# A change to a kernel

A Trainium2 kernel in raw Bass. Each change is traced through the code before it is run; then its result is given, and at the end why.

## The inputs

From the reference program:

~~~python
kernel_name = 'mk_conv_preact_d1_conv_nhwc768_9e1717'
_drawn_inputs = setup_inputs
def setup_inputs(seed: int = 0):
    np.random.seed(seed)
    _w = jnp.asarray
    def _rec_inputs():
        import jax
        import jax.numpy as jnp
        _gk = jax.random.key(seed)
        x = -0.0001538 + 1 * jax.random.normal(jax.random.fold_in(_gk, 1), (8, 32, 32, 768), jnp.float32)
        return x
    x = _rec_inputs()
    def _L0_conv_setup():
        import jax, jax.numpy as jnp
        import numpy as np
        B, Hs, Ws, DIM = (8, 32, 32, 768)
        NH, HD = (12, 64)
        def get_rel_pos(size, rel_pos):
            coords = jnp.arange(size)[:, None] - jnp.arange(size)[None, :] + (size - 1)
            return rel_pos[coords]
        key = jax.random.key(seed)
        ks = jax.random.split(key, 7)
        inv = 1.0 / np.sqrt(DIM)
        return {'x': jax.random.normal(ks[0], (B, Hs, Ws, DIM), jnp.float32), 'qkv_w': jax.random.normal(ks[1], (3 * DIM, DIM), jnp.float32) * inv, 'qkv_b': jax.random.normal(ks[2], (3 * DIM,), jnp.float32) * 0.02, 'proj_w': jax.random.normal(ks[3], (DIM, DIM), jnp.float32) * inv, 'proj_b': jax.random.normal(ks[4], (DIM,), jnp.float32) * 0.02, 'rel_pos_h': jax.random.normal(ks[5], (2 * Hs - 1, HD), jnp.float32) * 0.02, 'rel_pos_w': jax.random.normal(ks[6], (2 * Ws - 1, HD), jnp.float32) * 0.02}
    _L0_conv_all = _L0_conv_setup()
    _L0_conv_in = {k: v for k, v in _L0_conv_all.items() if k in ('qkv_w', 'qkv_b', 'proj_w', 'proj_b', 'rel_pos_h', 'rel_pos_w', )}
    del _L0_conv_all
    return {
        "x": x,
        "L0_conv_qkv_w": _L0_conv_in["qkv_w"],
        "L0_conv_qkv_b": _L0_conv_in["qkv_b"],
        "L0_conv_proj_w": _L0_conv_in["proj_w"],
        "L0_conv_proj_b": _L0_conv_in["proj_b"],
        "L0_conv_rel_pos_h": _L0_conv_in["rel_pos_h"],
        "L0_conv_rel_pos_w": _L0_conv_in["rel_pos_w"],
    }
def setup_inputs(seed=0):
    import zlib
    import numpy as np
    out = dict(_drawn_inputs(seed))
    spreads = {}
    factors = {'L0_conv_qkv_b': 2.739,
     'L0_conv_proj_b': 2.841,
     'L0_conv_rel_pos_h': 3.294,
     'L0_conv_rel_pos_w': 2.838}
    for name, (base, spread) in spreads.items():
        noise = np.random.default_rng([zlib.crc32(name.encode()), seed]).standard_normal(out[name].shape)
        drawn = base * np.exp(spread * noise) if base else spread * noise
        out[name] = jnp.asarray(drawn.astype(out[name].dtype))
    for name, factor in factors.items():
        out[name] = (out[name] * factor).astype(out[name].dtype)
    return out
~~~

## The kernel

This version passes the check below. Parts that the changes do not touch are left out, as marked.

~~~python
from contextlib import ExitStack
import numpy as np
import concourse.bass as bass
from concourse import mybir
F32 = mybir.dt.float32
F32R = mybir.dt.float32r
ACT = mybir.ActivationFunctionType
ALU = mybir.AluOpType
AX_X = mybir.AxisListType.X
P = 128
B, HS, WS, C = 8, 32, 32, 768
T = HS * WS
HALF = T // 2
QUAD = P // 4
NH, D = 12, 64
NPAIR = NH // 2
NIT = B * NPAIR
CB = C // P
KB = T // P
# ... lines 20 to 24 left out
def positive(value):
    return not isinstance(value, int) or value > 0
def words(ap):
    return ap.bitcast(F32)
def project_qkv(nc, x_t, w_t, bias_cols, group_mean, qk_hi, qk_lo, v_rows):
    QK = 2 * CB
    VN = C // 2
    VG = 2 * (HALF // P)
    NG = QK + VG
    BANKS, SLOTS = 5, 4
    with ExitStack() as ctx:
        sb = lambda name, shape, dt: ctx.enter_context(nc.sbuf_tensor(name, shape, dt))
        sem = lambda name: ctx.enter_context(nc.semaphore(name))
# ... lines 38 to 58 left out
        ps = ctx.enter_context(nc.psum_tensor("ps_qkv", [P, BANKS, HALF], F32))
# ... lines 60 to 63 left out
        w_hi_done = sem("w_hi_done")
# ... lines 65 to 84 left out
        def _(sp):
# ... lines 86 to 101 left out
            def image(i, last):
                for h in range(2):
# ... lines 104 to 117 left out
                    for g in range(VG):
                        sp.wait_ge(v_out, VG + n * VG + g + 1)
                        kb, c = h * (HALF // P) + g // 2, g % 2
                        dst = v_rows[i, c * (NPAIR // 2):(c + 1) * (NPAIR // 2), :, kb, :].rearrange("j p d -> p j d")
# ... lines 122 to 130 left out
        def _(act):
# ... lines 132 to 175 left out
        def _(pool):
# ... lines 177 to 180 left out
        def _(dve):
# ... lines 182 to 188 left out
            def statistics(i):
                base = 1 + i * STEPS
                first = isinstance(i, int) and i == 0
# ... lines 192 to 224 left out
            def image(i, last):
                normalise(2 * i + 1, 1, i)
                for h in range(2):
# ... lines 228 to 230 left out
                    for g in range(QK):
                        s = g % SLOTS
                        first = isinstance(n, int) and n == 0
# ... lines 234 to 256 left out
        def _(pe):
# ... lines 258 to 260 left out
            def image(i, last):
                for h in range(2):
                    n = 2 * i + h
                    pe.wait_ge(x_lo_done, n + 1)
                    for g in range(NG):
# ... lines 266 to 269 left out
                        else:
                            before = g - BANKS - QK if g >= BANKS else g - BANKS
                            pe.wait_ge(v_out, VG + n * VG + before + 1)
                        if g < QK:
                            out = ps[:, g % BANKS, :]
                            cols = slice(g * P, (g + 1) * P)
# ... lines 276 to 280 left out
                        else:
# ... lines 282 to 284 left out
                            cols = slice(2 * C + c * VN, 2 * C + (c + 1) * VN)
                            for k in range(CB):
                                a = [(x_hi, w_hi), (x_hi, w_lo), (x_lo, w_hi)]
                                for j, (x, w) in enumerate(a):
                                    last_mm = nc.tensor.matmul(out, x[:, h, k, toks], w[:, k, cols],
                                                               start=(k == 0 and j == 0), stop=(k == CB - 1 and j == 2))
                        last_mm.then_inc(group_done, 1)
                        first = isinstance(n, int) and n == 0
                        if h == 0 and not last and g == (QK + 5 if first else QK - 2):
                            group_average(gmean_ps, part_mean, moments[:, :], i + 1)
                        if h == 0 and not last and g == (QK + 7 if first else QK + 2):
# ... lines 296 to 298 left out
            group_average(gvar_ps, part_var, spread[:, 0:2], 0)
            pe.wait_ge(q_lo_done, 3)
            image(0, False)
# ... lines 302 to 315 stand in the diff
        sem = lambda name: ctx.enter_context(nc.semaphore(name))
        two = lambda name, shape, dt: [sb(f"{name}{i}", shape, dt) for i in range(2)]
        q_pair = [sb(f"q_pair{i}", [P, 2, T], F32R) for i in range(3)]
        k_crossed = two("k_crossed", [P, 2, T], F32R)
        q_biased = two("q_biased", [P, 2, T], F32R)
        k_biased = two("k_biased", [P, 2, T], F32R)
        q_max, k_max = ([shared[:, (2 * a + s) * 2 * T:(2 * a + s + 1) * 2 * T].rearrange("p (e t) -> p e t", e=2)
                         for s in range(2)] for a in range(2))
        q_local = two("q_local", [P, NVAR, HALF], F32R)
        k_local = sb("k_local", [P, 2 * P], F32R)
        v = two("v", [P, KB, P], F32)
        table_hi = sb("table_hi", [P, P], F32R)
# ... lines 328 to 333 stand in the diff
        den = sb("den", [P, HALF], F32)
        den_cols = sb("den_cols", [P, 2 * T // P], F32)
        rec_cols = sb("rec_cols", [P, 2 * T // P], F32)
        rec = sb("rec", [P, T], F32)
        o = sb("o", [P, T], F32)
        ones = sb("ones", [P, D], F32)
# ... lines 340 to 342 left out
        mx_t = sb("mx_t", [2 * KB, P], F32R)
        ps_s = pb("ps_s", [P, 2, T])
        ps_o = pb("ps_o", [P, T])
# ... lines 346 to 357 stand in the diff
        w_hi_done, w_lo_done = sem("w_hi_done2"), sem("w_lo_done")
        k_copied, q_copied = sem("k_copied"), sem("q_copied")
        tile_done, max_done, max_ready, max_t_ps, max_t_done = (
            sem(n) for n in ("tile_done", "max_done", "max_ready", "max_t_ps", "max_t_done"))
        wp_in = [sem(f"wp_in{i}") for i in range(4)]
        wp_hi_done, wp_lo_done = sem("wp_hi_done"), sem("wp_lo_done")
        s_done, exp_done, pv_done = sem("s_done"), sem("exp_done"), sem("pv_done")
        sums = [sem("sum0"), sem("sum1")]
        den_done, den_out, rec_small, raw_out, o_done = (
            sem(n) for n in ("den_done", "den_out", "rec_small", "raw_out", "o_done"))
        block = ctx.enter_context(nc.Block())
        SCORES = 2 * KB
# ... lines 370 to 390 stand in the diff
            for n in range(3):
                pair(n, n)
            with engine.Fori(0, NIT // 6 - 1) as j:
                for i in range(6):
                    pair(6 * j + 3 + i, (3 + i) % 6)
            for n in range(NIT - 3, NIT):
                pair(n, n % 6)
        def last_in_bank(bank, t):
            return max((i for i in range(t) if BANK[i] == bank), default=None)
        def offs_bank(n, c):
# ... lines 401 to 408 stand in the diff
        def _(sp):
            both = lambda src, n: src[n].rearrange("(e p) t -> p e t", e=2)
            def load_pair(n, u):
                sp.dma_start(words(q_pair[u][own[0], :, :]), both(q_hi_d, n)).then_inc(pair_in, 16)
                sp.dma_start(words(q_pair[u][own[1], :, :]), both(q_lo_d, n)).then_inc(pair_in, 16)
            def load_crossed(n, s):
                sp.dma_start(words(k_crossed[s][own[0], :, :]), both(k_lo_d, n)).then_inc(crossed_in, 16)
                sp.dma_start(words(k_crossed[s][own[1], :, :]), both(k_hi_d, n)).then_inc(crossed_in, 16)
            def load_w_high(n, s):
                sp.wait_ge(w_hi_done, 2 * (n + 1))
# ... lines 419 to 469 stand in the diff
            def load_wp(k):
                sp.dma_start(wp_slots[k % 4], proj_w_t[k * P:(k + 1) * P, :]).then_inc(wp_in[k % 4], 16)
            sp.wait_ge(memsets, 1)
            for a, table in enumerate(rel_tables):
                for e in range(2):
                    sp.dma_start(offs[own[e], 0, a * D:a * D + NREL], table).then_inc(tables_in, 16)
            load_pair(0, 0)
            load_max_operands(0, 0)
            sp.dma_start(raw[w_rows, :], one_hots[HS:]).then_inc(consts_in, 16)
            sp.dma_start(raw[top_rows, :], one_hots[0:HS]).then_inc(consts_in, 16)
            sp.dma_start(rec[w_rows, :], one_hots[HS:]).then_inc(consts_in, 16)
            sp.dma_start(rec[top_rows, :], one_hots[HS:]).then_inc(consts_in, 16)
            sp.dma_start(o[:, 0:2 * P], local_hots).then_inc(consts_in, 16)
            sp.dma_start(ident[:, :], identity).then_inc(consts_in, 16)
# ... lines 484 to 499 stand in the diff
            load_max_rows(0, 0)
            def pair(n, i):
                s = i % 2
                more = before(n, NIT - 2)
                if positive(SCORES * n):
                    sp.wait_ge(s_done, SCORES * n)
                if more:
                    load_pair(n + 2, (i + 2) % 3)
                if before(n, NIT - 1):
                    load_crossed(n + 1, 1 - s)
                    load_local(n + 1, 1 - s)
                    load_w_high(n + 1, 1 - s)
                    if positive(KB * n):
                        sp.wait_ge(pv_done, KB * n)
                    load_v(n + 1, 1 - s)
                if more:
                    sp.wait_ge(tile_done, TILES * (n + 1))
                    sp.wait_ge(k_copied, n + 1)
# ... lines 518 to 534 stand in the diff
                    for k in range(4, CB):
                        sp.wait_ge(wp_lo_done, k - 3)
                        load_wp(k)
                if before(n, NIT - 1):
                    load_max_rows(n + 1, 1 - s)
            pairs(sp, pair)
            store_o(NIT - 2)
            store_o(NIT - 1)
            sp.wait_ge(o_stored, 16 * NIT)
        @block.gpsimd
        def _(pool):
            nc.gpsimd.memset(offs[:, 0, 0:P], 0.0).then_inc(memsets, 1)
            nc.gpsimd.memset(ones[:, :], 1.0).then_inc(memsets, 1)
            nc.gpsimd.memset(mx[:, :], 0.0).then_inc(memsets, 1)
            def w_low(n, s, e):
# ... lines 550 to 556 stand in the diff
                w_low(0, 0, e)
                pool.wait_ge(w_lo_done, e + 1)
            def pair(n, i):
                if before(n, NIT - 1):
                    if positive(n):
                        for e in range(2):
                            pool.wait_ge(sums[e], (KB - 1) * n)
                    for e in range(2):
                        w_low(n + 1, 1 - i % 2, e)
                        pool.wait_ge(w_lo_done, 2 * (n + 1) + e + 1)
                for kb in range(1, KB):
                    for e in range(2):
                        pool.wait_ge(exp_done, SCORES * n + 2 * kb + e + 1)
                        if kb == 1:
                            if positive(n):
                                pool.wait_ge(den_done, n)
                            nc.gpsimd.tensor_tensor(prob_sum[:, e, :], prob[:, e, 0, :], prob[:, e, 1, :], ALU.add).then_inc(sums[e], 1)
                        else:
                            pool.wait_ge(sums[e], (KB - 1) * n + kb - 1)
                            nc.gpsimd.tensor_tensor(prob_sum[:, e, :], prob_sum[:, e, :], prob[:, e, kb % SLOTS, :],
# ... lines 577 to 579 left out
        def _(act):
            act.wait_ge(tables_in, 16 * 4)
            nc.scalar.activation(table_hi[:, :], offs[:, 0, 0:P], ACT.Identity).then_inc(table_hi_done, 1)
            act.wait_ge(tables_done, 1)
            def copy_offs(n, c):
# ... lines 585 to 594 stand in the diff
                if positive(n):
                    act.wait_ge(o_done, n)
                nc.scalar.activation(raw[:, :], ps_o[:, :], ACT.Identity).then_inc(raw_out, 1)
            def copy_k(n, s):
                act.wait_ge(max_in, MAX_IN * (n + 1))
                if positive(SCORES * (n - 1)):
                    act.wait_ge(s_done, SCORES * (n - 1))
                nc.scalar.activation(k_biased[s][own[0], :, :], words(k_max[s][own[0], :, :]), ACT.Identity).then_inc(k_copied, 1)
            def copy_q(n, s, u):
                act.wait_ge(pair_in, 32 * (n + 1))
                if positive(SCORES * (n - 1)):
# ... lines 606 to 621 stand in the diff
            for s in range(2):
                for e in range(2):
                    nc.scalar.activation(k_max[s][own[1], e, :], raw[own[1], :], ACT.Identity).then_inc(max_hots, 1)
# ... lines 625 to 627 left out
            for c in range(4):
                copy_offs(1, c)
            w_high(1, 1)
            def exp(n, kb, e):
                act.wait_ge(s_done, SCORES * n + 2 * kb + e + 1)
                if positive(KB * n + kb - SLOTS + 1):
# ... lines 634 to 636 left out
                nc.scalar.activation(prob[:, e, kb % SLOTS, :], ps_s[:, e, :], ACT.Exp).then_inc(exp_done, 1)
            def pair(n, i):
# ... lines 639 to 647 stand in the diff
                    if kb == 0 and positive(n):
# ... lines 649 to 656 stand in the diff
                        w_high(n + 2, s)
            pairs(act, pair)
            copy_output(NIT - 1)
        @block.vector
        def _(dve):
            dve.wait_ge(table_hi_done, 1)
            nc.vector.tensor_tensor(table_lo[:, :], offs[:, 0, 0:P], words(table_hi[:, :]), ALU.subtract).then_inc(tables_done, 1)
            def h_low(n, c):
                e, half, bank = c // 2, c % 2, offs_bank(n, c)
# ... lines 666 to 672 stand in the diff
                dve.wait_ge(tile_done, TILES * n + t + 1)
                if t == 0 and positive(n):
                    dve.wait_ge(max_ready, n)
                nc.vector.reduce_max(half_max[:, t:t + 1], aux[:, BANK[t] * HALF:(BANK[t] + 1) * HALF], AX_X).then_inc(max_done, 1)
            def negate_max(n):
                dve.wait_ge(max_done, TILES * (n + 1))
                if positive(n):
# ... lines 680 to 682 left out
                if positive(n):
                    dve.wait_ge(max_first_in, 16 * n)
                    dve.wait_ge(max_rest_in, 16 * (NVAR - 1) * n)
# ... lines 686 to 704 left out
            for c in range(4):
                h_low(1, c)
            for u in range(2 * KB):
                dve.wait_ge(tile_done, 2 * (u + 1))
                nc.vector.reduce_max(half_max[:, 2 * u:2 * u + 2], ps_s[:, u % 2, :].rearrange("p (h t) -> p h t", h=2),
                                     AX_X).then_inc(max_done, 2)
            dve.wait_ge(memsets, MEMSETS)
            negate_max(0)
            def pair(n, i):
                more = before(n, NIT - 2)
                last = isinstance(n, int) and n == NIT - 1
                def tiles(first, end):
                    if before(n, NIT - 1):
                        for t in range(first, end):
# ... lines 719 to 733 stand in the diff
                    negate_max(n + 1)
                if positive(n):
# ... lines 736 to 742 stand in the diff
                        dve.wait_ge(wp_hi_done, k + 1)
                        nc.vector.tensor_tensor(wp_lo[:, k, :], wp_slots[k % 4], words(wp_hi[:, k, :]),
                                                ALU.subtract).then_inc(wp_lo_done, 1)
            pairs(dve, pair)
            dve.wait_ge(den_done, NIT)
            nc.vector.reciprocal(rec[:, :], aux[:, :]).then_inc(last_rec, 1)
            dve.wait_ge(last_rec, 1)
            dve.wait_ge(raw_out, NIT)
            dve.wait_ge(o_stored, 16 * (NIT - 1))
            nc.vector.tensor_tensor(o[:, :], raw[:, :], rec[:, :], ALU.mult).then_inc(o_done, 1)
        @block.tensor
        def _(pe):
            def offsets(n, c, u):
                pe.wait_ge(pair_in, 32 * (n + 1))
                e, half, bank = c // 2, c % 2, offs_bank(n, c)
                cols, at = slice(half * HALF, (half + 1) * HALF), slice(bank * HALF, (bank + 1) * HALF)
                if isinstance(n, int) and n < 2:
                    if 4 * n + c >= 2:
# ... lines 761 to 768 stand in the diff
                e, qb, half = t // (2 * KB), t // 2 % KB, t % 2
                if t == 0:
                    pe.wait_ge(max_in, MAX_IN * (n + 1))
                    pe.wait_ge(w_hi_done, 2 * (n + 1))
                    pe.wait_ge(max_t_done, n)
# ... lines 774 to 785 stand in the diff
                mm.then_inc(tile_done, 1)
            def transpose_max(n):
                pe.wait_ge(max_ready, n + 1)
                nc.tensor.transpose(aux[:, 0:P], mx[:, :], ident[:, :]).then_inc(max_t_ps, 1)
            def local_scores(n, s, kb):
                if kb == 0:
                    pe.wait_ge(local_in, LOCAL_IN * (n + 1))
                    pe.wait_ge(max_first_in, 16 * (n + 1))
                if kb == 2:
                    pe.wait_ge(max_rest_in, 16 * (NVAR - 1) * (n + 1))
                if positive(SCORES * n + 2 * kb):
                    pe.wait_ge(exp_done, SCORES * n + 2 * kb)
                keys = slice(kb % 2 * P, (kb % 2 + 1) * P)
# ... lines 799 to 805 stand in the diff
                if kb == 0 and e == 0:
                    if j == 0:
                        pe.wait_ge(crossed_in, 32 * (n + 1))
# ... lines 809 to 815 stand in the diff
                    cols = slice(half * HALF, (half + 1) * HALF)
                    mm = nc.tensor.matmul(ps_s[:, e, cols], k[:, e, keys], q[:, e, cols], start=False, stop=(j == 1))
                if j == 1:
                    mm.then_inc(s_done, 1)
            def values(n, s, kb):
                pe.wait_ge(exp_done, SCORES * n + 2 * kb + 2)
                if kb == 0:
                    pe.wait_ge(v_in, 16 * (n + 1))
                    if positive(n):
                        pe.wait_ge(raw_out, n)
                for half in range(2):
                    for e in range(2):
                        cols = slice(half * HALF, (half + 1) * HALF)
                        mm = nc.tensor.matmul(ps_o[own[e], cols], v[s][:, kb, own[e]], prob[:, e, kb % SLOTS, cols],
# ... lines 830 to 840 stand in the diff
                    for half in range(2):
                        for e in range(2):
                            cols = slice(half * HALF, (half + 1) * HALF)
                            mm = nc.tensor.matmul(aux[own[e], cols], ones[:, :], prob_sum[:, e, cols], start=True, stop=True)
# ... lines 845 to 851 stand in the diff
            for n in range(2):
                for c in range(4):
                    offsets(n, c, n)
# ... lines 855 to 857 left out
            pe.wait_ge(max_in, MAX_IN)
            pe.wait_ge(w_hi_done, 2)
            for u in range(2 * KB):
                e, qb = u // KB, u % KB
                if u >= 2:
                    pe.wait_ge(max_done, 2 * (u - 1))
                for half in range(2):
                    cols = slice(half * HALF, (half + 1) * HALF)
                    mm = nc.tensor.matmul(ps_s[:, u % 2, cols], q_max[0][:, e, qb * P:(qb + 1) * P], k_max[0][:, e, cols],
                                          start=True, stop=True)
                mm.then_inc(tile_done, 2)
            pe.wait_ge(offs_out, 16)
            pe.wait_ge(h_lo_out, 8)
            transpose_max(0)
            pe.wait_ge(max_done, TILES)
            local_scores(0, 0, 0)
            def step(n, i, kb):
                s = i % 2
                t = FIRST_TILE[kb]
                more = before(n, NIT - 2)
                def fill(place):
                    nonlocal t
                    if before(n, NIT - 1):
                        for at, _ in TILE_AT[kb]:
# ... lines 882 to 889 stand in the diff
                scores(n, i, 0, kb, 0)
                fill(1)
# ... lines 892 to 899 left out
                elif positive(n):
                    values(n - 1, 1 - s, KB - 1)
                if kb == 1 and positive(n):
# ... lines 903 to 913 left out
def project_out(nc, x_t, o_pairs, w_hi, w_lo, v_bias_cols, bias_cols, out_t):
    with ExitStack() as ctx:
        sb = lambda name, shape, dt: ctx.enter_context(nc.sbuf_tensor(name, shape, dt))
        sem = lambda name: ctx.enter_context(nc.semaphore(name))
# ... lines 918 to 924 left out
        ps = ctx.enter_context(nc.psum_tensor("ps_y", [P, CB, HALF], F32))
# ... lines 926 to 933 left out
        def _(sp):
            def load_o(i, h):
                cols = slice(h * HALF, (h + 1) * HALF)
                sp.dma_start(o_raw[:, h], o_pairs[i].rearrange("j p t -> p j t")[:, :, cols]).then_inc(o_in[h], 16)
            def load_x(i, h):
                cols = slice(h * HALF, (h + 1) * HALF)
# ... lines 940 to 963 left out
        def _(act):
# ... lines 965 to 978 left out
        def _(dve):
# ... lines 980 to 1007 left out
        def _(pe):
            def image(i, first):
                for h in range(2):
                    n = 2 * i + h
                    pe.wait_ge(o_lo_done, n + 1)
                    for g in range(CB):
                        if not (first and h == 0):
                            pe.wait_ge(y_done, (n - 1) * CB + g + 1)
                        cols = slice(g * P, (g + 1) * P)
                        for k in range(CB):
                            for j, (w, o) in enumerate(((w_hi, o_hi), (w_hi, o_lo), (w_lo, o_hi))):
                                mm = nc.tensor.matmul(ps[:, g, :], w[:, k, cols], o[:, h, k, :],
                                                      start=(k == 0 and j == 0), stop=(k == CB - 1 and j == 2))
                        mm.then_inc(block_done, 1)
            image(0, True)
            with pe.Fori(1, B) as i:
                image(i, False)
def build(nc, io):
    scratch = lambda name, shape: nc.dram_tensor(name, shape, F32, kind="Internal").ap()
# ... lines 1027 to 1033 stand in the diff
    project_qkv(nc, io["x_t"], io["qkv_w_t"], io["qk_bias"], io["group_mean"],
                [by_image(a) for a in qk_hi], [by_image(a) for a in qk_lo],
                v_d.rearrange("(i j) p k d -> i j p k d", j=NPAIR))
    with ExitStack() as ctx:
# ... lines 1038 to 1044 stand in the diff
    q = np.arange(P) // PER_GROUP
# ... lines 1046 to 1055 stand in the diff
def kernel(x, L0_conv_qkv_w, L0_conv_qkv_b, L0_conv_proj_w, L0_conv_proj_b, L0_conv_rel_pos_h, L0_conv_rel_pos_w):
    import concourse.bacc as bacc
    from concourse.bass_utils import run_bass_kernel_spmd
    cols = lambda v: np.ascontiguousarray(np.asarray(v).reshape(-1, P).T)
    qkv_b = np.asarray(L0_conv_qkv_b)
    arrays = {
        "x_t": np.ascontiguousarray(np.asarray(x).reshape(B, T, C).transpose(0, 2, 1)),
        "qkv_w_t": np.ascontiguousarray(np.asarray(L0_conv_qkv_w).T),
        "proj_w_t": np.ascontiguousarray(np.asarray(L0_conv_proj_w).T),
# ... lines 1065 to 1071 stand in the diff
    nc = bacc.Bacc("TRN2", target_bir_lowering=False, num_devices=1)
    io = {n: nc.dram_tensor(n, a.shape, F32, kind="ExternalInput").ap() for n, a in arrays.items()}
    io["out_t"] = nc.dram_tensor("out_t", (B, C, T), F32, kind="ExternalOutput").ap()
    build(nc, io)
    result = run_bass_kernel_spmd(nc, [arrays], core_ids=[0])
    out = result.results[0]["out_t"]
    return np.ascontiguousarray(out.transpose(0, 2, 1)).reshape(B, HS, WS, C)
~~~

## The check

Each version is built for the chip and then run in the instruction-level simulator with its race detector on. The run must end, and the outputs must be finite and agree with the reference within bounds. A version can fail by a data race, a semaphore race, a deadlock, NaN or inf, wrong values, a read of memory that it has not written, or a refusal by the build. The simulator fills memory that was never written with NaN and refuses most reads of bytes that still belong to an earlier tile. The race detector takes semaphore waits and drains, with what follows from them, as order. Queue order serves between TensorE's matmuls and transposes, except in the row-tile case below; on another engine it does not order a compute instruction's write after an earlier compute instruction's read, whatever the distance. It also counts as data races, when nothing orders them, two engines on one PSUM bank and 32-partition quadrant, reads included; two matmuls from different row tiles of one tiling mode into one bank and quadrant; and two Pool instructions in which different Q7 cores both read or both write the same 16 partitions, the cores being counted from each operand's start partition. A wait on an engine's compute instruction covers its earlier compute instructions. Most reads of SBUF or PSUM bytes last written under another tensor's name are refused, padding included.

## Change 1, to the kernel above

~~~diff
--- before.py
+++ after.py
@@ -302,14 +302,13 @@
             with pe.Fori(1, B - 1) as i:
                 image(i, False)
             image(B - 1, True)
-def attend(nc, qk_hi, qk_lo, v_pairs, rel_tables, one_hots, local_hots, identity, h_scratch, w_scratch, den_scratch,
+def attend(nc, qk_hi, qk_lo, v_pairs, rel_tables, one_hots, local_hots, identity, h_scratch, h_shifted, w_scratch, den_scratch,
            rec_scratch, o_pairs, proj_w_t, shared):
     q_hi_d, k_hi_d = qk_hi
     q_lo_d, k_lo_d = qk_lo
     SLOTS = 4
     NVAR = HS // 8
     LOCAL = 17
-    HROWS = 2 * (D + HS - 1)
     with ExitStack() as ctx:
         sb = lambda name, shape, dt: ctx.enter_context(nc.sbuf_tensor(name, shape, dt))
         pb = lambda name, shape: ctx.enter_context(nc.psum_tensor(name, shape, F32))
@@ -328,6 +327,7 @@
         table_lo = sb("table_lo", [P, P], F32R)
         offs = sb("offs", [P, 2, T], F32)
         offs_low = sb("offs_low", [P, 2, T], F32)
+        by_column = lambda rows: rows.rearrange("p e t -> p (e t)").rearrange("p (w e h) -> p e h w", w=WS, e=2)
         prob = sb("prob", [P, 2, SLOTS, T], F32)
         prob_sum = sb("prob_sum", [P, 2, T], F32)
         raw = sb("raw", [P, T], F32)
@@ -346,12 +346,12 @@
         aux = pb("aux", [P, T])
         own = [slice(0, D), slice(D, P)]
         w_rows, top_rows = slice(D, D + WS), slice(D + WS, P)
-        w_raw = offs_low[w_rows, :, :]
+        offs_w, w_raw = by_column(offs[own[1], :, :]), by_column(offs_low[w_rows, :, :])
         last_rec = sem("last_rec")
         tables_in, table_hi_done, tables_done = sem("tables_in"), sem("table_hi_done"), sem("tables_done")
         consts_in, max_hots, w_hots, memsets = sem("consts_in"), sem("max_hots"), sem("w_hots"), sem("memsets")
-        pair_in, crossed_in, local_in, max_in, w_in, offs_stored, max_first_in, max_rest_in, v_in, o_stored = (
-            sem(n) for n in ("pair_in", "crossed_in", "local_in", "max_in", "w_in", "offs_stored", "max_first_in",
+        pair_in, crossed_in, local_in, max_in, w_in, h_stored, w_stored, h_shifted_done, max_first_in, max_rest_in, v_in, o_stored = (
+            sem(n) for n in ("pair_in", "crossed_in", "local_in", "max_in", "w_in", "h_stored", "w_stored", "h_shifted", "max_first_in",
                              "max_rest_in", "v_in", "o_stored"))
         den_stored, den_in, rec_stored, rec_in = (sem(n) for n in ("den_stored", "den_in", "rec_stored", "rec_in"))
         offs_done, offs_out, h_lo_out = sem("offs_done"), sem("offs_out"), sem("h_lo_out")
@@ -370,21 +370,21 @@
         TILES = 2 * 2 * KB
         TILE_AT = (((0, 0), (1, 1), (2, 0), (3, 1), (4, 0)),
                    ((0, 0), (1, 1), (3, 1)),
-                   ((0, 1), (1, 0), (2, 1), (4, 1)),
-                   ((0, 1), (1, 0), (2, 1), (4, 1)),
-                   ((0, 1), (1, 0), (2, 1), (4, 1)),
+                   ((1, 1), (3, 1)),
+                   ((0, 1), (2, 1), (4, 1)),
                    ((0, 1), (1, 0), (2, 1), (3, 0), (4, 1), (4, 0)),
-                   ((0, 0), (0, 1), (1, 0), (2, 1), (3, 0), (4, 1)),
+                   ((0, 1), (0, 0), (1, 1), (2, 0), (3, 1), (4, 0)),
+                   ((0, 1), (0, 0), (1, 1), (2, 0), (3, 1), (4, 0), (4, 1)),
                    ())
-        OFFS_STEP = (1, 2, 3, 4)
-        OFFS_PLACE = (2, 4, 4, 4)
+        OFFS_AT = ((1, 2), (2, 0), (2, 4), (3, 3))
         PER_STEP = [len(at) for at in TILE_AT]
         FIRST_TILE = [sum(PER_STEP[:kb]) for kb in range(KB + 1)]
         BANK = [bank for at in TILE_AT for _, bank in at]
         MEMSETS = 3
         LOCAL_IN = 16 * 4
         MAX_IN = 16 * 3
-        OFFS_STORED = 16 * 6
+        H_STORED = 16 * 4
+        H_SHIFTED = 16 * 4
         wp_slots = [offs[:, 0, 0:C], offs[:, 1, 0:C], offs_low[:, 0, 0:C], offs_low[:, 1, 0:C]]
         wp_hi, wp_lo = (shared[:, i * CB * C:(i + 1) * CB * C].rearrange("p (k n) -> p k n", k=CB) for i in range(2))
         def pairs(engine, pair):
@@ -401,8 +401,6 @@
             return c % 2 if isinstance(n, int) and n < 2 else 0
         def before(n, end):
             return not isinstance(n, int) or n < end
-        def by_column(ap):
-            return ap.rearrange("p (w h) -> p h w", h=HS)
         def by_row(ap):
             return ap.rearrange("p (h w) -> p h w", w=WS)
         @block.sync
@@ -419,51 +417,43 @@
                 sp.dma_start(words(q_biased[s][top_rows, :, :]), words(q_max[s][w_rows, :, :])).then_inc(w_in, 16)
             def load_v(n, s):
                 sp.dma_start(v[s][:, :, :], v_pairs[n]).then_inc(v_in, 16)
-            def store_offs(n, s, e):
+            def store_h(n, s, e):
                 sp.wait_ge(offs_out, 8 * n + 4 * (e + 1))
-                sp.dma_start(w_scratch[s, e], offs[own[1], e, :]).then_inc(offs_stored, 16)
+                sp.dma_start(h_scratch[s, e, 0], offs[own[0], e, :]).then_inc(h_stored, 16)
                 sp.wait_ge(h_lo_out, 4 * n + 2 * (e + 1))
-                for low, src in enumerate((offs, offs_low)):
-                    dst = bass.AP(h_scratch.tensor, ((2 * s + e) * HROWS + low) * T, [[2 * T, D], [2 * T + WS, HS], [1, WS]])
-                    sp.dma_start(dst, by_row(src[own[0], e, :])).then_inc(offs_stored, 16)
+                sp.dma_start(h_scratch[s, e, 1], offs_low[own[0], e, :]).then_inc(h_stored, 16)
+            def store_w(n, s):
+                sp.dma_start(w_scratch[s], offs[own[1], :, :].rearrange("p e t -> p (e t)")).then_inc(w_stored, 16)
+            def shift_h(n, s, e):
+                sp.wait_ge(h_stored, H_STORED * n + 32 * (e + 1))
+                for low in range(2):
+                    src = bass.AP(h_scratch.tensor, ((2 * s + e) * 2 + low) * D * T, [[T, HS], [T + WS, HS], [1, WS]])
+                    dst = h_shifted[s, e].rearrange("(j low) t -> low j t", low=2)[low]
+                    sp.dma_start(dst.rearrange("j (a b) -> j a b", b=WS), src).then_inc(h_shifted_done, 16)
             def load_max_operands(n, s):
                 sp.dma_start(words(q_max[s][own[0], :, :]), both(q_hi_d, n)).then_inc(max_in, 16)
                 sp.dma_start(words(k_max[s][own[0], :, :]), both(k_hi_d, n)).then_inc(max_in, 16)
             def load_h_high(n, s):
-                sp.wait_ge(offs_stored, OFFS_STORED * (n + 1))
-                src = bass.AP(h_scratch.tensor, (2 * s * HROWS + 2 * (HS - 1)) * T, [[2 * T, HS], [HROWS * T, 2], [1, T]])
+                sp.wait_ge(h_shifted_done, H_SHIFTED * (n + 1))
+                src = h_shifted[s].rearrange("e (j low) t -> low j e t", low=2)[0]
                 sp.dma_start(words(q_max[s][top_rows, :, :]), src).then_inc(max_in, 16)
             def load_w(n, s):
-                for e in range(2):
-                    src = bass.AP(w_scratch.tensor, (2 * s + e) * D * T, [[T, WS], [T + HS, WS], [1, HS]])
-                    sp.dma_start(w_raw[:, e, :].rearrange("p (a b) -> p a b", b=HS), src).then_inc(w_in, 16)
+                sp.wait_ge(w_stored, 16 * (n + 1))
+                src = bass.AP(w_scratch.tensor, s * D * 2 * T, [[2 * T, WS], [2 * T + 2 * HS, WS], [1, 2 * HS]])
+                dst = offs_low[w_rows, :, :].rearrange("p e t -> p (e t)").rearrange("p (w b) -> p w b", b=2 * HS)
+                sp.dma_start(dst, src).then_inc(w_in, 16)
             def load_local(n, s):
                 for g in range(4):
                     e, half = g // 2, g % 2
                     rows = slice(32 * g, 32 * g + LOCAL - 1)
-                    src = bass.AP(h_scratch.tensor, ((2 * s + e) * HROWS + 2 * (HS - 1)) * T + half * HALF,
-                                  [[T, LOCAL - 1], [(LOCAL - 1) * T, NVAR], [1, HALF]])
+                    src = h_shifted[s, e].rearrange("(v r) t -> r v t", v=NVAR)[:, :, half * HALF:(half + 1) * HALF]
                     sp.dma_start(words(q_local[s][rows, :, :]), src).then_inc(local_in, 16)
             def load_max_rows(n, s):
                 sp.wait_ge(max_t_done, n + 1)
                 src = words(mx_t[:, :])
-                for var in range(NVAR):
+                for var in reversed(range(NVAR)):
                     dst = words(q_local[s][LOCAL - 1:P:32, var, :]).rearrange("p (a b) -> p a b", b=P)
-                    sp.dma_start(dst, src).then_inc(max_rest_in if var else max_first_in, 16)
-            def reshape_denominators(n):
-                sp.wait_ge(den_out, n + 1)
-                sp.dma_start(den_scratch.rearrange("e (h t) -> (e h) t", h=2), den[0:P:QUAD, :]).then_inc(den_stored, 16)
-                sp.wait_ge(den_stored, 16 * (n + 1))
-                sp.dma_start(den_cols[:, :], den_scratch.rearrange("e (p j) -> (e p) j", j=2 * T // P)).then_inc(den_in, 16)
-            def spread_reciprocals(n):
-                sp.wait_ge(rec_small, n + 1)
-                sp.dma_start(rec_scratch.rearrange("e (p j) -> (e p) j", j=2 * T // P), rec_cols[:, :]).then_inc(rec_stored, 16)
-                if positive(n):
-                    sp.wait_ge(o_done, n)
-                sp.wait_ge(rec_stored, 16 * (n + 1))
-                for e in range(2):
-                    src = bass.AP(rec_scratch.tensor, e * T, [[0, D], [1, T]])
-                    sp.dma_start(rec[own[e], :], src).then_inc(rec_in, 16)
+                    sp.dma_start(dst, src).then_inc(max_first_in if var == NVAR - 1 else max_rest_in, 16)
             def store_o(n):
                 sp.wait_ge(o_done, n + 1)
                 sp.dma_start(o_pairs[n], o[:, :]).then_inc(o_stored, 16)
@@ -484,16 +474,22 @@
             sp.wait_ge(pair_in, 32)
             load_pair(1, 1)
             for e in range(2):
-                store_offs(0, 0, e)
+                store_h(0, 0, e)
+            store_w(0, 0)
+            for e in range(2):
+                shift_h(0, 0, e)
+            load_w(0, 0)
             load_h_high(0, 0)
-            load_w(0, 0)
             load_local(0, 0)
             load_crossed(0, 0)
             load_w_high(0, 0)
             load_v(0, 0)
             load_max_operands(1, 1)
             for e in range(2):
-                store_offs(1, 1, e)
+                store_h(1, 1, e)
+            store_w(1, 1)
+            for e in range(2):
+                shift_h(1, 1, e)
             load_h_high(1, 1)
             sp.wait_ge(w_lo_done, 2)
             load_w(1, 1)
@@ -518,17 +514,15 @@
                     load_max_operands(n + 2, s)
                 if positive(n - 1):
                     store_o(n - 2)
-                if positive(n):
-                    reshape_denominators(n - 1)
                 if more:
-                    store_offs(n + 2, s, 0)
-                if positive(n):
-                    spread_reciprocals(n - 1)
-                if more:
-                    store_offs(n + 2, s, 1)
-                    load_h_high(n + 2, s)
+                    store_h(n + 2, s, 0)
+                    shift_h(n + 2, s, 0)
+                    store_h(n + 2, s, 1)
+                    store_w(n + 2, s)
                     sp.wait_ge(w_lo_done, 2 * (n + 2))
                     load_w(n + 2, s)
+                    shift_h(n + 2, s, 1)
+                    load_h_high(n + 2, s)
                 if isinstance(n, int) and n == NIT - 1:
                     for k in range(4):
                         load_wp(k)
@@ -550,7 +544,7 @@
                 pool.wait_ge(w_hi_done, 2 * n + e + 1)
                 if positive(SCORES * (n - 1)):
                     pool.wait_ge(s_done, SCORES * (n - 1))
-                nc.gpsimd.tensor_tensor(by_row(q_biased[s][w_rows, e, :]), by_column(w_raw[:, e, :]),
+                nc.gpsimd.tensor_tensor(by_row(q_biased[s][w_rows, e, :]), w_raw[:, e],
                                         words(by_row(q_max[s][w_rows, e, :])), ALU.subtract).then_inc(w_lo_done, 1)
             pool.wait_ge(memsets, MEMSETS)
             for e in range(2):
@@ -585,10 +579,11 @@
                 e, half, bank = c // 2, c % 2, offs_bank(n, c)
                 act.wait_ge(offs_done, 4 * n + c + 1)
                 if half == 0 and positive(n):
-                    act.wait_ge(offs_stored, OFFS_STORED * n)
+                    act.wait_ge(h_stored, H_STORED * n)
+                    act.wait_ge(w_stored, 16 * n)
                 cols, at = slice(half * HALF, (half + 1) * HALF), slice(bank * HALF, (bank + 1) * HALF)
                 nc.scalar.activation(offs[own[0], e, cols].bitcast(F32R), aux[own[0], at], ACT.Identity).then_inc(offs_out, 1)
-                nc.scalar.activation(by_column(offs[own[1], e, :])[:, half * HS // 2:(half + 1) * HS // 2, :],
+                nc.scalar.activation(offs_w[:, e, half * HS // 2:(half + 1) * HS // 2, :],
                                      by_row(aux[own[1], at]), ACT.Identity).then_inc(offs_out, 1)
             def copy_output(n):
                 act.wait_ge(pv_done, KB * (n + 1))
@@ -606,16 +601,32 @@
                     act.wait_ge(s_done, SCORES * (n - 1))
                 nc.scalar.activation(q_biased[s][own[0], :, :], words(q_pair[u][own[0], :, :]), ACT.Identity).then_inc(q_copied, 1)
             def w_high(n, s):
-                act.wait_ge(w_in, 16 * (3 * n + 2))
+                act.wait_ge(w_in, 32 * n + 16)
                 if positive(n - 1):
                     act.wait_ge(tile_done, TILES * (n - 1))
                 for e in range(2):
-                    nc.scalar.activation(by_row(q_max[s][w_rows, e, :]), by_column(w_raw[:, e, :]), ACT.Identity).then_inc(w_hi_done, 1)
+                    nc.scalar.activation(by_row(q_max[s][w_rows, e, :]), w_raw[:, e], ACT.Identity).then_inc(w_hi_done, 1)
             def copy_denominators(n):
                 act.wait_ge(den_done, n + 1)
                 if positive(n):
                     act.wait_ge(den_stored, 16 * n)
-                nc.scalar.activation(den[:, :], aux[:, 0:HALF], ACT.Identity).then_inc(den_out, 1)
+                nc.scalar.activation(den[:, :], aux[:, HALF:T], ACT.Identity).then_inc(den_out, 1)
+            def store_denominators(n):
+                act.wait_ge(den_out, n + 1)
+                act.dma_start(den_scratch.rearrange("e (h t) -> (e h) t", h=2), den[0:P:QUAD, :]).then_inc(den_stored, 16)
+            def load_denominators(n):
+                act.wait_ge(den_stored, 16 * (n + 1))
+                act.dma_start(den_cols[:, :], den_scratch.rearrange("e (p j) -> (e p) j", j=2 * T // P)).then_inc(den_in, 16)
+            def store_reciprocals(n):
+                act.wait_ge(rec_small, n + 1)
+                act.dma_start(rec_scratch.rearrange("e (p j) -> (e p) j", j=2 * T // P), rec_cols[:, :]).then_inc(rec_stored, 16)
+            def spread_reciprocals(n):
+                if positive(n):
+                    act.wait_ge(o_done, n)
+                act.wait_ge(rec_stored, 16 * (n + 1))
+                for e in range(2):
+                    src = bass.AP(rec_scratch.tensor, e * T, [[0, D], [1, T]])
+                    act.dma_start(rec[own[e], :], src).then_inc(rec_in, 16)
             for c in range(4):
                 copy_offs(0, c)
             act.wait_ge(consts_in, 16 * 6)
@@ -639,9 +650,13 @@
                 s = i % 2
                 more = before(n, NIT - 2)
                 for kb in range(KB):
+                    if kb == 2 and more:
+                        copy_offs(n + 2, 1)
                     exp(n, kb, 0)
                     if kb == 1 and more:
                         copy_offs(n + 2, 0)
+                    if kb == 3 and positive(n):
+                        load_denominators(n - 1)
                     exp(n, kb, 1)
                     if kb == 0 and before(n, NIT - 1):
                         copy_k(n + 1, 1 - s)
@@ -649,8 +664,13 @@
                         copy_output(n - 1)
                     if kb == 1 and positive(n):
                         copy_denominators(n - 1)
-                    if kb in OFFS_STEP[1:] and more:
-                        copy_offs(n + 2, OFFS_STEP.index(kb))
+                        store_denominators(n - 1)
+                    if kb in (2, 3) and more:
+                        copy_offs(n + 2, kb)
+                    if kb == 4 and positive(n):
+                        store_reciprocals(n - 1)
+                    if kb == 5 and positive(n):
+                        spread_reciprocals(n - 1)
                     if kb == 5 and before(n, NIT - 1):
                         copy_q(n + 1, 1 - s, (i + 1) % 3)
                     if kb == 6 and more:
@@ -666,7 +686,7 @@
                 cols, at = slice(half * HALF, (half + 1) * HALF), slice(bank * HALF, (bank + 1) * HALF)
                 dve.wait_ge(offs_out, 8 * n + 2 * c + 1)
                 if half == 0 and positive(n):
-                    dve.wait_ge(offs_stored, OFFS_STORED * n)
+                    dve.wait_ge(h_stored, H_STORED * n)
                 nc.vector.tensor_tensor(offs_low[own[0], e, cols].bitcast(F32R), aux[own[0], at], offs[own[0], e, cols],
                                         ALU.subtract).then_inc(h_lo_out, 1)
             def row_max(n, t):
@@ -719,15 +739,22 @@
                             row_max(n + 1, t)
                 for kb in range(KB):
                     first, end = FIRST_TILE[kb], FIRST_TILE[kb + 1]
-                    if kb == OFFS_STEP[0]:
+                    if kb == 1:
                         tiles(first, first + 2)
                         if more:
                             h_low(n + 2, 0)
                         tiles(first + 2, end)
+                    elif kb == 2:
+                        tiles(first, first + 1)
+                        if more:
+                            h_low(n + 2, 1)
+                        tiles(first + 1, end)
+                        if more:
+                            h_low(n + 2, 2)
                     else:
                         tiles(first, end)
-                        if kb in OFFS_STEP and more:
-                            h_low(n + 2, OFFS_STEP.index(kb))
+                        if kb == 3 and more:
+                            h_low(n + 2, 3)
                     if kb == 3 and positive(n):
                         invert_denominators(n - 1)
                 if before(n, NIT - 1):
@@ -736,7 +763,7 @@
                     normalise(n - 1)
                 if last:
                     dve.wait_ge(k_copied, NIT)
-                    dve.wait_ge(w_in, 48 * NIT)
+                    dve.wait_ge(w_in, 32 * NIT)
                     for k in range(CB):
                         dve.wait_ge(wp_in[k % 4], 16 * (k // 4 + 1))
                         nc.vector.tensor_copy(wp_hi[:, k, :], wp_slots[k % 4]).then_inc(wp_hi_done, 1)
@@ -761,8 +788,12 @@
                         pe.wait_ge(offs_out, 8 * n + 2 * (c - 1))
                         pe.wait_ge(h_lo_out, 4 * n + c - 1)
                 else:
-                    behind = last_in_bank(0, FIRST_TILE[OFFS_STEP[c]] + sum(at[0] <= OFFS_PLACE[c] for at in TILE_AT[OFFS_STEP[c]]))
+                    step, place = OFFS_AT[c]
+                    behind = last_in_bank(0, FIRST_TILE[step] + sum(at < place for at, _ in TILE_AT[step]))
                     pe.wait_ge(max_done, TILES * (n - 1) + behind + 1)
+                    if c > 0:
+                        pe.wait_ge(offs_out, 8 * n + 2 * c)
+                        pe.wait_ge(h_lo_out, 4 * n + c)
                 nc.tensor.matmul(aux[:, at], table_hi[:, :], q_pair[u][:, e, cols], start=True, stop=False)
                 nc.tensor.matmul(aux[:, at], table_lo[:, :], q_pair[u][:, e, cols], start=False, stop=True).then_inc(offs_done, 1)
             def max_tile(n, s, t, place, kb):
@@ -774,12 +805,11 @@
                 behind = last_in_bank(BANK[t], t)
                 if behind is not None:
                     pe.wait_ge(max_done, TILES * n + behind + 1)
-                if kb == 2 and BANK[t] == 0 and positive(n - 1):
+                if t == FIRST_TILE[2] and positive(n - 1):
                     pe.wait_ge(den_out, n - 1)
-                if kb - 1 in OFFS_STEP[1:] and BANK[t] == 0 and before(n, NIT - 1):
-                    c = OFFS_STEP.index(kb - 1)
-                    pe.wait_ge(offs_out, 8 * (n + 1) + 2 * (c + 1))
-                    pe.wait_ge(h_lo_out, 4 * (n + 1) + c + 1)
+                if t == FIRST_TILE[4] + 1 and before(n, NIT - 1):
+                    pe.wait_ge(offs_out, 8 * (n + 2))
+                    pe.wait_ge(h_lo_out, 4 * (n + 2))
                 bank = slice(BANK[t] * HALF, (BANK[t] + 1) * HALF)
                 mm = nc.tensor.matmul(aux[:, bank], q_max[s][:, e, qb * P:(qb + 1) * P],
                                       k_max[s][:, e, half * HALF:(half + 1) * HALF], start=True, stop=True)
@@ -799,7 +829,7 @@
                 for g in range(4):
                     rows = slice(32 * g, 32 * g + LOCAL)
                     nc.tensor.matmul(ps_s[:, g // 2, g % 2 * HALF:(g % 2 + 1) * HALF], k_local[rows, keys],
-                                     q_local[s][rows, kb // 2, :], start=True, stop=False)
+                                     q_local[s][rows, NVAR - 1 - kb // 2, :], start=True, stop=False)
             def scores(n, i, e, kb, j):
                 s = i % 2
                 keys = slice(kb * P, (kb + 1) * P)
@@ -809,7 +839,7 @@
                     else:
                         pe.wait_ge(k_copied, n + 1)
                         pe.wait_ge(q_copied, n + 1)
-                        pe.wait_ge(w_in, 16 * 3 * (n + 1))
+                        pe.wait_ge(w_in, 32 * (n + 1))
                         pe.wait_ge(w_lo_done, 2 * (n + 1))
                 k, q = ((k_crossed[s], q_pair[i % 3]), (k_biased[s], q_biased[s]))[j]
                 for half in range(2):
@@ -830,11 +860,8 @@
                                               start=(kb == 0), stop=(kb == KB - 1))
                 mm.then_inc(pv_done, 1)
             def denominators(n):
-                if before(n, NIT - 3):
-                    pe.wait_ge(offs_out, 8 * (n + 3) + 2)
-                    pe.wait_ge(h_lo_out, 4 * (n + 3) + 1)
-                elif n == NIT - 3:
-                    pe.wait_ge(max_done, TILES * (n + 2) + last_in_bank(0, FIRST_TILE[2]) + 1)
+                if before(n, NIT - 2):
+                    pe.wait_ge(max_done, TILES * (n + 2) + FIRST_TILE[2])
                 for e in range(2):
                     pe.wait_ge(sums[e], (KB - 1) * (n + 1))
                 if isinstance(n, int) and n == NIT - 1:
@@ -845,7 +872,7 @@
                 else:
                     for g in range(4):
                         cols = slice(g % 2 * HALF, (g % 2 + 1) * HALF)
-                        mm = nc.tensor.matmul(aux[g * QUAD:(g + 1) * QUAD, 0:HALF], ones[:, 0:QUAD], prob_sum[:, g // 2, cols],
+                        mm = nc.tensor.matmul(aux[g * QUAD:(g + 1) * QUAD, HALF:T], ones[:, 0:QUAD], prob_sum[:, g // 2, cols],
                                               start=True, stop=True)
                 mm.then_inc(den_done, 1)
             pe.wait_ge(tables_done, 1)
@@ -882,8 +909,9 @@
                             if at == place:
                                 max_tile(n + 1, 1 - s, t, place, kb)
                                 t += 1
-                    if more and kb in OFFS_STEP and OFFS_PLACE[OFFS_STEP.index(kb)] == place:
-                        offsets(n + 2, OFFS_STEP.index(kb), (i + 2) % 3)
+                    for c in range(4):
+                        if more and OFFS_AT[c] == (kb, place):
+                            offsets(n + 2, c, (i + 2) % 3)
                 if kb == KB - 1 and before(n, NIT - 1):
                     transpose_max(n + 1)
                 fill(0)
@@ -1027,7 +1055,8 @@
     qk_hi = [scratch(f"{n}_hi_d", (NIT, P, T)) for n in "qk"]
     qk_lo = [scratch(f"{n}_lo_d", (NIT, P, T)) for n in "qk"]
     v_d = scratch("v_d", (NIT, P, KB, P))
-    h_scratch, w_scratch = scratch("h_d", (2, 2, 2 * (D + HS - 1), T)), scratch("w_d", (2, 2, D, T))
+    h_scratch, h_shifted = scratch("h_d", (2, 2, 2, D, T)), scratch("h_shifted_d", (2, 2, 2 * HS, T))
+    w_scratch = scratch("w_d", (2, D, 2 * T))
     den_scratch, rec_scratch = scratch("den_d", (2, T)), scratch("rec_d", (2, T))
     o_d = scratch("o_d", (NIT, P, T))
     by_image = lambda ap: ap.rearrange("(i j) p t -> i (j p) t", j=NPAIR)
@@ -1038,7 +1067,7 @@
         shared = ctx.enter_context(nc.sbuf_tensor("shared", [P, 2 * CB * C], F32R))
         wp_hi, wp_lo = (shared[:, i * CB * C:(i + 1) * CB * C].rearrange("p (k n) -> p k n", k=CB) for i in range(2))
         attend(nc, qk_hi, qk_lo, v_d, (io["rel_h_t"], io["rel_w_t"]), io["one_hots"], io["local_hots"], io["identity"],
-               h_scratch, w_scratch, den_scratch, rec_scratch, o_d, io["proj_w_t"], shared)
+               h_scratch, h_shifted, w_scratch, den_scratch, rec_scratch, o_d, io["proj_w_t"], shared)
         project_out(nc, io["x_t"], o_d.rearrange("(i j) p t -> i j p t", j=NPAIR), wp_hi, wp_lo, io["v_bias"],
                     io["proj_bias"], io["out_t"])
 def shape_constants():
@@ -1046,10 +1075,10 @@
     token = np.arange(T)
     j = np.arange(HS)[:, None]
     row, key = np.arange(P)[:, None] % 32, np.arange(2 * P)[None, :]
-    near = row // 2 == key // WS
+    near = row // 2 == 7 - key // WS
     return {
         "group_mean": (q[:, None] == q[None, :]).astype(np.float32) / PER_GROUP,
-        "one_hots": np.concatenate([j == token // WS, WS - 1 - j == token % WS]).astype(np.float32),
+        "one_hots": np.concatenate([HS - 1 - j == token // WS, WS - 1 - j == token % WS]).astype(np.float32),
         "local_hots": np.where(row < 16, near, row == 16).astype(np.float32),
         "identity": np.eye(P, dtype=np.float32),
     }
@@ -1065,7 +1094,7 @@
         "qk_bias": cols(qkv_b[:2 * C]),
         "v_bias": cols(qkv_b[2 * C:]),
         "proj_bias": cols(L0_conv_proj_b),
-        "rel_h_t": np.ascontiguousarray(np.asarray(L0_conv_rel_pos_h).T[:, ::-1]),
+        "rel_h_t": np.ascontiguousarray(np.asarray(L0_conv_rel_pos_h).T),
         "rel_w_t": np.ascontiguousarray(np.asarray(L0_conv_rel_pos_w).T),
         **shape_constants(),
     }
~~~

### Trace

1. The diff in order:
- `attend` gains `h_shifted`; HROWS goes. `by_column` becomes a (w e h) view used for `offs_w` and `w_raw`.
- Semaphore `offs_stored` splits into `h_stored`, `w_stored` and `h_shifted_done`.
- `TILE_AT` changes, `OFFS_AT` replaces step and place, and the constants become H_STORED = 64 and H_SHIFTED = 64.
- SP: `store_h`, `store_w`, `shift_h` and a one-DMA `load_w`; `load_max_rows` is reversed; the denominator DMAs leave SP.
- The SP prologue and `pair` are reordered.
- ACT: new waits in `copy_offs` and `w_high`; the denominator copy reads bank 1; four denominator DMA functions arrive.
- DVE: `h_low` is placed anew.
- PE: waits in `offsets`, `max_tile` and `denominators`; the variant index is reversed.
- DRAM shapes, hot constants and the unreversed `rel_h_t`.

2. Tile plan. The steps hold 5+3+2+3+6+6+7+0 = 32 = TILES tiles, so `FIRST_TILE` is 0, 5, 8, 10, 13, 19, 25, 32, 32. Places ascend within each step, so `fill` meets the tiles in list order.

3. Bank 0. Offsets run at (1,2), (2,0), (2,4) and (3,3). Does a bank-0 tile fall between them? Steps 2 and 3 hold bank 1 only, and step 1's bank-0 tile is t=5 at place 0. For c=0 and c=1, `last_in_bank` gives 5, so `max_done` must reach TILES*(n-1)+6. For c>0 the added `offs_out` 8n+2c and `h_lo_out` 4n+c cover both readers of the previous piece. The next bank-0 tile is t=14 = FIRST_TILE[4]+1, which waits `offs_out` 8*(n+2). With tile pair m = step+1 and offsets pair step+2, that is all four pieces. Closed.

4. Bank 1. `denominators(n)` waits `max_done` TILES*(n+2)+8, which covers tiles 6 and 7. The following tile, t=8, waits `den_out` n-1 with tile pair n = step+1, exactly the copy made in this step. Tile 7 sits at place 3 and must precede the call; the lines between are left out. The last `denominators(NIT - 1)` writes both banks. Its PE wait on `sums` depends on exponentials that ACT issued after the earlier copy, which orders that read.

5. Could ACT and DVE wait on each other? At kb 1, DVE takes tiles 5 and 6, then `h_low` 0, then tile 7. `h_low` needs the ACT copy behind `exp(n, 1, 0)`, whose scores precede the denominators. At kb 2, ACT copies piece 1 before its first exponential; PE issued that piece at place 0. Pieces 2 and 3 follow likewise. `load_denominators` at kb 3 precedes DVE's inversion, and `store_reciprocals` at kb 4 waits for it. No cycle appears.

6. The denominator DMAs. `den` is rewritten after `den_stored`; `rec_cols` after ACT's `rec_stored` wait, through the next `den_in`; `rec` after `o_done`. `rec_scratch` is rewritten after `copy_output` has waited for the earlier `o_done`. All close. Removing them from SP also removes a `den_out` wait ahead of `load_wp`. Is `w_low(NIT - 1)` still ordered before it? SP still waits `s_done` 8*2*(NIT-1). Late scores need exponentials whose slot reuse depends on Pool sums issued after `w_low`; the slot-wait lines are partly left out.

7. Values. Shifted row j at query row a takes table row j+a. The index a-kh+31 gives j = 31-kh, matching `HS - 1 - j == token // WS`; the highest row is 62 < 64. For width, steps 2T and 2T+2*HS give row j+w and block w of the (w e h) layout, matching `w_raw`. Local group v holds keys reversed within 8 rows (`7 - key // WS`), and variant `NVAR - 1 - kb // 2` is read. `load_max_rows` puts variant 3 on `max_first_in`, the one kb 0 uses. Consistent.

8. `w_in` counts. Each pair adds 16 for `load_w` and 16 for `load_w_high`, so `w_high(n)` at 32n+16 is the total issued by then. Counts of scores and of the last DVE wait scale likewise.

9. `h_stored` in the loop. `store_h(n + 2, s, 0)` issues two DMAs, then `shift_h(..., 0)` waits 64m+32 (m = n+2) before `store_h(..., 1)` issues two more. Only e=0's increments can meet that wait, since the previous pair's total of 64m was waited for by its own e=1 shift. The e=1 shift waits 64m+64. Clean.

10. `h_stored` in the prologue is ordered differently:
`for e in range(2): store_h(0, 0, e)`, then `store_w(0, 0)`, then `for e in range(2): shift_h(0, 0, e)`.
Four DMAs with 16 increments each are issued before the first wait, which is `sp.wait_ge(h_stored, 32)` for e=0. Does anything hold e=1's stores until e=0's have landed? Between them stand only `offs_out` and `h_lo_out` waits. `copy_offs` and `h_low` test `h_stored` only when `half == 0 and positive(n)`, and n = 0 skips it. So nothing orders them.

11. Can one queue order the completions? The Trainium skill's DMA page says completion is not FIFO per issuing engine, and that DMAs in flight sharing one semaphore can meet a wait before the earlier one has landed. A value of 32 can come from 16+16 of e=1, or from parts of all four. `shift_h(0, 0, 0)` may then read `h_scratch[0, 0]` before it is written. Pair 1 repeats it: all four stores precede the wait for 64+32. Passing code elsewhere keeps such counts apart, as with `sp.wait_ge(pair_in, 32)` before `load_pair(1, 1)` and the split of `max_first_in` from `max_rest_in`.

12. Weighing. Banks, shapes, layouts and denominator chains close on the printed lines. The prologue wait on a partial count, with four DMAs of both halves in flight, is ambiguous on every run and is met before the first pair. It is a wait that different increments can meet; the unordered scratch read follows from it. The forecast is a semaphore race; the remaining doubt is whether the detector counts same-queue DMA increments as ordered.

Verdict before the run: it fails with a semaphore race (chance of passing: 22 in 100).

### Result

The version failed with a semaphore race.

~~~text
SemaphoreRace: SP (I-3993) waits for semaphore $147 h_stored >= 32, which can be met by SP (I-3984) (incremented it to 16), SP (I-3986) (incremented it to 32) and also by SP (I-3988) (incremented it to 48), SP (I-3990) (incremented it to 64): on hardware the wait may pass after either.
~~~

## Trying a fix

Steps 10 and 11 found it. The wait for `h_stored` 32 is `shift_h(0, 0, 0)`; I-3984 and I-3986 are the e=0 stores, I-3988 and I-3990 the e=1 stores. Pair 1 repeats this at 96. Each half needs its shift before the next half's stores.

~~~diff
--- before.py
+++ after.py
@@ -476,7 +476,6 @@
             for e in range(2):
                 store_h(0, 0, e)
+                shift_h(0, 0, e)
             store_w(0, 0)
-            for e in range(2):
-                shift_h(0, 0, e)
             load_w(0, 0)
             load_h_high(0, 0)
@@ -488,7 +487,6 @@
             for e in range(2):
                 store_h(1, 1, e)
+                shift_h(1, 1, e)
             store_w(1, 1)
-            for e in range(2):
-                shift_h(1, 1, e)
             load_h_high(1, 1)
             sp.wait_ge(w_lo_done, 2)
~~~

In both prologue pairs SP now waits for 32, 64, 96 and 128 before it issues any later `h_stored` increment, as the loop does. The totals stay the same, and `store_w` still follows the `offs_out` wait for all pieces, so no new cycle appears. The remaining risk is a fault that the first one hid, likely in the bank 0 and bank 1 waits, the moved denominator DMAs or left-out lines. Chance of passing: 70 in 100.

The patched version failed with a semaphore race.

~~~text
SemaphoreRace: SP (I-4011) increments semaphore 145:max_in from 48 to 64 and is not ordered after Activation (I-5702)'s wait for it >= 48, which can be met by SP (I-4001) (incremented it to 48) and also by this update: on hardware the wait may pass after either.
~~~

### A second try, on top of the first

The first fault is gone; another that it hid now shows. Pair 0 owes `max_in` 48: 32 from `load_max_operands(0, 0)` and 16 from `load_h_high(0, 0)`, I-4001. I-4011 is the first DMA of `load_max_operands(1, 1)`; I-5702 is likely `copy_k(0, 0)`. The change put `load_w(0, 0)` ahead of `load_h_high(0, 0)`. Before, SP's `w_hi_done` wait followed a `w_in` wait on a DMA issued after the high rows, which likely ordered their increment too. Now it covers an earlier DMA. The loop has the same turn and may share the fault: `load_h_high(n + 1)` ends one pair, and `load_max_operands(n + 2)` waits only for `k_copied` n+1, that is `copy_k(n)`. SP must see each pair's full count before it adds to it. A wait there keeps the new DMA order.

~~~diff
--- before.py
+++ after.py
@@ -484,4 +484,5 @@
             load_w_high(0, 0)
             load_v(0, 0)
+            sp.wait_ge(max_in, MAX_IN)
             load_max_operands(1, 1)
             for e in range(2):
@@ -510,4 +511,5 @@
                     sp.wait_ge(tile_done, TILES * (n + 1))
                     sp.wait_ge(k_copied, n + 1)
+                    sp.wait_ge(max_in, MAX_IN * (n + 2))
                     load_max_operands(n + 2, s)
                 if positive(n - 1):
~~~

Pairs 0 to n+1 have issued MAX_IN * (n + 2) increments when the loop wait is met, and 48 are issued before the prologue wait. Both waits therefore need only DMAs already issued by SP, so they cannot deadlock. Every later `max_in` increment now follows those that the earlier waits count. What remains is a further hidden fault, in the denominator DMAs moved to ACT or in the bank waits. Chance of passing: 74 in 100.

The patched version passed the check.

The pass confirms that both races are gone in the simulator; the patched version was not run on a chip. It cures the faults by added order: in the prologue SP waits between the halves and before `load_max_operands(1, 1)`, and in the loop it waits before `load_max_operands(n + 2, s)`. No run tested the loop hunk alone. "Waits only for `k_copied`" is false: `sp.wait_ge(tile_done, TILES * (n + 1))` stands there too, and for n > 0 `sp.wait_ge(pv_done, KB * n)` ahead of it. Nor does `load_h_high` end a pair, since `load_max_rows` follows it. "SP must see each pair's full count" is too strict: an increment that is ordered after every wait for that count is safe too. The try guessed `copy_k(0, 0)` and the earlier order from left-out lines.

## Why change 1 failed

The rule for `h_stored` stands on the Trainium skill's DMA page: completion is not FIFO per issuing engine, and DMAs in flight sharing a semaphore can satisfy a wait early. Before the change, `load_h_high` waited for the whole `OFFS_STORED * (n + 1)`, so no partial count was tested. A chip could be harmed: the shift could read `h_scratch[0, 0]` before its stores land (not run).

The second fault has the same rule. A wait for a pair's full count is still unsafe if the next pair's increment is ordered neither after the wait nor after the increments that it counts. For `max_in`, an early increment of pair 1 could stand in for the last of pair 0.

The trace in hindsight. The forecast of a semaphore race was right. Step 10 decided it and step 11 supplied the rule. Step 9 holds too: the loop already waits for the e=0 stores before it issues the e=1 stores, as the patched prologue does. The result settles the doubt in step 12: being issued by one engine was not enough to order these increments.

The trace missed a second race. Step 8 recounted `w_in`, but no step followed `max_in` after `load_w` moved ahead of `load_h_high`; the first race hid this until it was mended. Steps 4 and 6 touched left-out lines; the patched version passes with those parts unchanged, though no run tested them alone.

To carry over. When a change splits a combined DMA wait into waits for parts, or reorders DMAs, check at each call site, prologue included, whether DMAs of a later part or pair can already be in flight on the same semaphore. Unless their increments are ordered after those that the wait counts, the count then does not say which DMA has landed.
